# A change to a kernel

A Trainium2 kernel in Tile for eight cores. Each change is traced through the code before it is run; then its result is given, and at the end why.

## The kernel

This version passes the check below.

~~~python
import numpy as np
import ml_dtypes
import concourse.bass as bass
import concourse.tile as tile
from concourse import mybir
F32 = mybir.dt.float32
F32R = mybir.dt.float32r
F16 = mybir.dt.float16
BF = mybir.dt.bfloat16
ACTF = mybir.ActivationFunctionType
ALU = mybir.AluOpType
AX = mybir.AxisListType
NB = 4
D = 256
S = 256
EPS = 1e-5
def input_shard_spec():
    mesh = ("core_a", "core_b", "hbm")
    return {"x": (mesh, None, None), "cond_1024": (mesh, None)}
def _tables():
    inv = 1.0 / (10000.0 ** (np.arange(0, 16, 2, dtype=np.float32) / 16.0))
    t = np.arange(S, dtype=np.float32)
    f = np.outer(inv.astype(np.float32), t).astype(np.float32)
    cos, sin = np.cos(f), np.sin(f)
    cos16 = np.concatenate([cos, cos], 0)
    sin16 = np.concatenate([sin, -sin], 0)
    rope = np.stack([np.tile(cos16, (8, 1)), np.tile(sin16, (8, 1))], 1)
    p = np.arange(128)
    odd = (p % 32) // 16
    mask = np.zeros((128, 4), np.float32)
    mask[:, 0] = odd == 0
    mask[:, 1] = odd == 1
    mask[:, 2] = (p % 32 == 16) | (p % 32 == 17)
    mask[:, 3] = (p % 32 == 0) | (p % 32 == 1)
    ident = np.eye(128, dtype=np.float32)
    swap = ident[(p // 16) * 16 + (p % 16 + 8) % 16]
    mats = np.stack([ident] + [m * (odd == e)[None, :] for e in range(2) for m in (ident, swap)], 1)
    return rope.astype(np.float32), mask, mats
def kernel(tc: tile.TileContext, ins: dict, outs: list) -> None:
    nc = tc.nc
    rope_np, mask_np, mats_np = _tables()
    rope_d = nc.inline_tensor(np.ascontiguousarray(rope_np), name="rope_tab")
    mask_d = nc.inline_tensor(np.ascontiguousarray(mask_np), name="mask_tab")
    mats_d = nc.inline_tensor(np.ascontiguousarray(mats_np).astype(ml_dtypes.bfloat16), name="mats_tab")
    import contextlib
    with contextlib.ExitStack() as es:
        cp = es.enter_context(tc.sbuf_pool(name="const", bufs=1))
        wk_ = es.enter_context(tc.sbuf_pool(name="work", bufs=2))
        w12 = es.enter_context(tc.sbuf_pool(name="work12", bufs=12))
        w3 = es.enter_context(tc.sbuf_pool(name="work3", bufs=3))
        w4 = es.enter_context(tc.sbuf_pool(name="work4", bufs=4))
        w1b = es.enter_context(tc.sbuf_pool(name="work1", bufs=1))
        pg = es.enter_context(tc.psum_pool(name="pg", bufs=3))
        po = es.enter_context(tc.psum_pool(name="po", bufs=1))
        ps1 = es.enter_context(tc.psum_pool(name="ps1", bufs=2))
        ps2 = es.enter_context(tc.psum_pool(name="ps2", bufs=2))
        def const(shape, dt, name):
            return cp.tile(shape, dt, name=name)
        def g(shape, dt, name):
            return pg.tile(shape, dt, name=name, tag="g")
        V, A, P, T = nc.vector, nc.scalar, nc.gpsimd, nc.tensor
        warm = const([128, 512], BF, "warm")
        V.memset(warm[:], 0.0)
        def wtile(name, kc, n):
            return const([128, kc, n], BF, name)
        def wload(t, name, eng):
            eng.dma_start(out=t[:], in_=ins[name][:, :].rearrange("(c p) o -> p c o", p=128))
        xs = const([128, 2 * NB, D], BF, "xs")
        mats = const([128, 5, 128], BF, "mats")
        ident = mats[:, 0, :]
        mask = const([128, 4], F32, "mask")
        rope = const([128, 2, S], F32, "rope")
        w1 = [wtile(f"w1_{n}", 2, 256) for n in range(2)]
        w2 = [wtile(f"w2_{n}", 2, 512) for n in range(2)]
        wq, wk, wv, wo = (wtile(n, 2, 256) for n in ("wq", "wk", "wv", "wo"))
        wg, wu = (wtile(n, 2, 1024) for n in ("wg", "wu"))
        wd = wtile("wd", 8, 256)
        wgn, wbn, wpn = (wtile(n, 2, 256) for n in ("wgn", "wbn", "wpn"))
        wqkv = const([128, 2, 3, D], BF, "wqkv")
        bqkv = const([128, 2, 3], BF, "bqkv")
        R0 = const([10, D], BF, "R0")
        R1 = const([11, D], BF, "R1")
        def xload(eng, b):
            eng.dma_start(out=xs[:, 2 * b:2 * b + 2, :], in_=ins["x"][b].rearrange("(q p) d -> p q d", p=128))
        def rload(eng, R, k, name, n=1):
            eng.dma_start(out=R[k:k + n, :], in_=ins[name][:].rearrange("(k d) -> k d", k=n))
        nc.sync.dma_start(out=R0[0:4, :], in_=ins["cond_1024"][:, :])
        rload(nc.scalar, R0, 4, "L0_cond_t1_b1")
        nc.gpsimd.dma_start(out=mats[:], in_=mats_d[:, :, :])
        wload(w1[0], "L0_cond_t1_w1", nc.sync)
        xload(nc.scalar, 0)
        rload(nc.gpsimd, R0, 5, "L0_cond_t1_b2", 2)
        rload(nc.scalar, R0, 7, "L0_cond_w_norm1")
        rload(nc.gpsimd, R0, 8, "L0_cond_bq")
        rload(nc.gpsimd, R0, 9, "L0_cond_bk")
        wload(wq, "L0_cond_wq", nc.sync)
        wload(w2[0], "L0_cond_t1_w2", nc.sync)
        wload(wk, "L0_cond_wk", nc.scalar)
        nc.gpsimd.dma_start(out=mask[:], in_=mask_d[:, :])
        nc.scalar.dma_start(out=rope[:], in_=rope_d[:, :, :])
        wload(wv, "L0_cond_wv", nc.sync)
        for b in range(1, NB):
            xload(nc.sync, b)
        R1ROWS = {}
        k = 0
        for nm, n in (("L0_cond_t2_b1", 1), ("L0_cond_t2_b2", 2), ("L0_cond_w_norm2", 1), ("L0_cond_bv", 1), ("L0_cond_bo", 1),
                      ("L1_cond_ln_g", 1), ("L1_cond_ln_b", 1), ("L1_cond_bg", 1), ("L1_cond_bb", 1), ("L1_cond_bp", 1)):
            R1ROWS[nm[8:]] = k
            rload(nc.gpsimd, R1, k, nm, n)
            k += n
        wload(wo, "L0_cond_wo", nc.sync)
        wload(w1[1], "L0_cond_t2_w1", nc.sync)
        wload(w2[1], "L0_cond_t2_w2", nc.sync)
        wload(wg, "L0_cond_w_gate", nc.sync)
        wload(wu, "L0_cond_w_up", nc.sync)
        wload(wd, "L0_cond_w_down", nc.sync)
        nc.sync.dma_start(out=wqkv[:], in_=ins["L1_cond_Wqkv"][:, :].rearrange("(c p j) i -> p c j i", p=128, j=3))
        wload(wgn, "L1_cond_Wg", nc.sync)
        wload(wbn, "L1_cond_Wb", nc.sync)
        wload(wpn, "L1_cond_Wp", nc.sync)
        nc.gpsimd.dma_start(out=bqkv[:], in_=ins["L1_cond_bqkv"][:].rearrange("(c p j) -> p c j", p=128, j=3))
        nhalf = const([128, 2], F32, "nhalf")
        V.memset(nhalf[:], -0.5)
        def rstd(out, var):
            V.tensor_scalar(out=out, in0=var, scalar1=EPS, scalar2=None, op0=ALU.add)
            P.tensor_tensor(out=out, in0=out, in1=nhalf[:, 0:1], op=ALU.pow)
        ones = const([1, 128], BF, "ones")
        V.memset(ones[:], 1.0)
        msts = []
        for i in range(2):
            m = const([128, 2, 4, 64], BF, f"mst{i}")
            P.memset(m[:], 0.0)
            msts.append(m)
        vxs = []
        for i in range(NB):
            vx = const([128, 2, 16, 18], F16, f"vx{i}")
            P.memset(vx[:], 1.0)
            vxs.append(vx)
        ident16 = const([128, 128], F16, "ident16")
        matr = const([128, 5, 128], F32R, "matr")
        identr = matr[:, 0, :]
        RT0 = const([128, 2, 10], BF, "RT0")
        RT1 = const([128, 2, 11], BF, "RT1")
        def cols(R, RT, n):
            pr = g([128, 2, 12], BF, "pr")
            for c in range(2):
                T.transpose(pr[:, c, 0:n], R[:, 128 * c:128 * c + 128], ident[0:n, 0:n])
            V.tensor_copy(out=RT[:], in_=pr[:, :, 0:n])
        cols(R0, RT0, 10)
        cT = RT0[:, :, 0:4]
        b1 = [RT0[:, :, 4], None]
        b2 = [RT0[:, :, 5:7], None]
        wn = [RT0[:, :, 7], None]
        bq, bk = RT0[:, :, 8], RT0[:, :, 9]
        def r1c(nm):
            return RT1[:, :, R1ROWS[nm]]
        def to_r(src, nm, eng, perm=False):
            t = const([128, 2, 256], F32R, nm)
            if not perm:
                if eng is A:
                    A.copy(out=t[:], in_=src[:])
                else:
                    eng.tensor_copy(out=t[:], in_=src[:])
            else:
                o = t[:].rearrange("p c (h t e) -> p (c h) t e", t=2, e=8)
                s_ = src[:].rearrange("p c (h t e) -> p (c h) t e", t=2, e=8)
                for k in range(2):
                    eng.tensor_copy(out=o[:, :, k, :], in_=s_[:, :, 1 - k, :])
            return t
        r1 = const([128, 8], F32, "r1")
        sq = const([128, 8], F32, "sq")
        dhi = const([128, 8, 128], BF, "dhi")
        dlo = const([128, 8, 128], BF, "dlo")
        def stat0(b):
            stat0a(b)
            stat0b(b)
        def stat0a(b):
            t0 = 2 * b
            for t in (t0, t0 + 1):
                junk = wk_.tile([128, D], F32, name="junk")
                A.activation(junk[:], xs[:, t, :], ACTF.Square, accum_out=sq[:, t:t + 1])
            V.tensor_scalar(out=r1[:, t0:t0 + 2], in0=sq[:, t0:t0 + 2], scalar1=1.0 / D, scalar2=EPS, op0=ALU.mult, op1=ALU.add)
            P.tensor_tensor(out=r1[:, t0:t0 + 2], in0=r1[:, t0:t0 + 2], in1=nhalf[:, 0:2], op=ALU.pow)
        def stat0b(b):
            for t in (2 * b, 2 * b + 1):
                V.tensor_scalar(out=dhi[:, t, :], in0=ident, scalar1=r1[:, t:t + 1], scalar2=None, op0=ALU.mult)
                V.scalar_tensor_tensor(out=dlo[:, t, :], in0=ident, scalar=r1[:, t:t + 1], in1=dhi[:, t, :], op0=ALU.mult, op1=ALU.subtract)
        stat0(0)
        V.tensor_copy(out=matr[:], in_=mats[:])
        wq_r = to_r(wq, "wq_r", A)
        wk_r = to_r(wk, "wk_r", A)
        wv_r = to_r(wv, "wv_r", A)
        bcol = const([128, 2, 2], F32, "bcol")
        for i, bb_ in enumerate((bq, bk)):
            V.tensor_copy(out=bcol[:, i, :], in_=bb_)
        ada = []
        def cond0(n):
            z = g([128, 2, NB], F32, f"z{n}")
            for oc in range(2):
                for kc in range(2):
                    T.matmul(z[:, oc, :], w1[n][:, kc, 128 * oc:128 * oc + 128], cT[:, kc, :], start=kc == 0, stop=kc == 1)
            z2 = const([128, 2, NB], F32, f"z2{n}")
            V.tensor_tensor(out=z2[:], in0=z[:], in1=b1[n].unsqueeze(2).to_broadcast([128, 2, NB]), op=ALU.add)
            th = const([128, 2, NB], F32, f"th{n}")
            A.activation(th[:], z2[:], ACTF.Tanh, scale=0.5)
            yield
            h2 = const([128, 2, NB], F32, f"h2{n}")
            V.scalar_tensor_tensor(out=h2[:], in0=th[:], scalar=1.0, in1=z2[:], op0=ALU.add, op1=ALU.mult)
            hh = const([128, 2, 2, NB], BF, f"hh{n}")
            h3 = const([128, 2, NB], F32, f"h3{n}")
            V.tensor_copy(out=hh[:, :, 0, :], in_=h2[:])
            V.tensor_tensor(out=h3[:], in0=h2[:], in1=hh[:, :, 0, :], op=ALU.subtract)
            V.tensor_copy(out=hh[:, :, 1, :], in_=h3[:])
            yield
            ss = g([128, 4, NB], F32, f"ss{n}")
            for oc in range(4):
                for j, (kc, hl) in enumerate([(0, 0), (0, 1), (1, 0), (1, 1)]):
                    T.matmul(ss[:, oc, :], w2[n][:, kc, 128 * oc:128 * oc + 128], hh[:, kc, hl, :], start=j == 0, stop=j == 3)
            sb = const([128, 4, NB], F32, f"sb{n}")
            for k in range(2):
                V.scalar_tensor_tensor(out=sb[:, 2 * k:2 * k + 2, :], in0=ss[:, 2 * k:2 * k + 2, :], scalar=0.5, in1=b2[n][:, :, k].unsqueeze(2).to_broadcast([128, 2, NB]), op0=ALU.mult, op1=ALU.add)
            a = const([128, 2, NB], F32, f"a{n}")
            V.scalar_tensor_tensor(out=a[:], in0=sb[:, 0:2, :], scalar=1.0, in1=wn[n].unsqueeze(2).to_broadcast([128, 2, NB]), op0=ALU.add, op1=ALU.mult)
            ada.append((a, sb))
            yield
        for _ in cond0(0):
            pass
        def fold_row(bias_cols, w, brow, nm):
            pr = g([1, D], F32, nm + "p")
            T.matmul(pr[:], bias_cols[:, 0:1], w[:, 0, :], start=True, stop=False)
            T.matmul(pr[:], bias_cols[:, 1:2], w[:, 1, :], start=False, stop=False)
            T.matmul(pr[:], ident[0:11, brow:brow + 1], R1[:], start=False, stop=True)
            row = const([1, D], F16, nm)
            V.tensor_copy(out=row[:], in_=pr[:])
            return row
        rows_ = {}
        def prep_l0():
            cols(R1, RT1, 11)
            b1[1] = r1c("t2_b1")
            k = R1ROWS["t2_b2"]
            b2[1] = RT1[:, :, k:k + 2]
            wn[1] = r1c("w_norm2")
            P.tensor_copy(out=ident16[:], in_=ident)
            yield
            yield from cond0(1)
            rows_[0] = fold_row(r1c("bv"), wo, R1ROWS["bo"], "row0")
            yield
        L1 = {}
        def prep_l1():
            def tr(src_fn, nm, eng, scale=None):
                dst = const([128, 2, 256], BF, nm)
                pt = g([128, 2, 256], BF, nm + "p")
                for kc in range(2):
                    for oc in range(2):
                        T.transpose(pt[:, kc, 128 * oc:128 * oc + 128], src_fn(oc)[:, 128 * kc:128 * kc + 128], ident)
                if scale is not None:
                    V.tensor_scalar(out=dst[:], in0=pt[:], scalar1=scale, scalar2=None, op0=ALU.mult)
                elif eng is A:
                    A.copy(out=dst[:], in_=pt[:])
                else:
                    V.tensor_copy(out=dst[:], in_=pt[:])
                return dst
            for j, nm in enumerate(("wqT", "wkT", "wvT")):
                L1[nm] = tr(lambda oc, j=j: wqkv[:, oc, j, :], nm, A)
                yield
            L1["wpT"] = tr(lambda oc: wpn[:, oc, :], "wpT", V, 1.0 / 16.0)
            yield
            wgT = tr(lambda oc: wgn[:, oc, :], "wgT", A)
            yield
            wbT = tr(lambda oc: wbn[:, oc, :], "wbT", A)
            yield
            gp = g([128, 2, 2, NB], F32, "gp")
            for i, w in enumerate((wgT, wbT)):
                for oc in range(2):
                    for kc in range(2):
                        T.matmul(gp[:, i, oc, :], w[:, kc, 128 * oc:128 * oc + 128], cT[:, kc, :], start=kc == 0, stop=kc == 1)
            def bc(nm):
                return r1c(nm).unsqueeze(2).to_broadcast([128, 2, NB])
            gb = const([128, 2, 2, NB], F32, "gb")
            V.tensor_tensor(out=gb[:, 0], in0=gp[:, 0], in1=bc("bg"), op=ALU.add)
            V.tensor_tensor(out=gb[:, 1], in0=gp[:, 1], in1=bc("bb"), op=ALU.add)
            Ac = const([128, 2, NB], F32, "Ac")
            Bc = const([128, 2, NB], F32, "Bc")
            V.tensor_tensor(out=Ac[:], in0=gb[:, 0], in1=bc("ln_g"), op=ALU.mult)
            V.tensor_tensor(out=Bc[:], in0=gb[:, 0], in1=bc("ln_b"), op=ALU.mult)
            V.tensor_tensor(out=Bc[:], in0=Bc[:], in1=gb[:, 1], op=ALU.add)
            L1["A"], L1["B"] = Ac, Bc
            yield
            def sel(nm):
                k = R1ROWS[nm]
                return ident[0:11, k:k + 1].to_broadcast([11, 128])
            lnp = g([128, 2, D], F32, "lnp")
            for i, nm in enumerate(("ln_g", "ln_b")):
                T.matmul(lnp[:, i, :], sel(nm), R1[:], start=True, stop=True)
            lnb = const([128, 2, D], F32, "lnb")
            A.copy(out=lnb[:], in_=lnp[:])
            At = const([128, NB, D], F32, "At")
            Bt = const([128, NB, D], F32, "Bt")
            L1["At"], L1["Bt"] = At, Bt
            for b in range(NB):
                pb = g([128, 2, D], F32, "pb")
                for i, (w, nm) in enumerate(((wgT, "bg"), (wbT, "bb"))):
                    for kc in range(2):
                        T.matmul(pb[:, i, :], cT[:, kc, b:b + 1].to_broadcast([128, 128]), w[:, kc, :], start=kc == 0, stop=False)
                    T.matmul(pb[:, i, :], sel(nm), R1[:], start=False, stop=True)
                gbt = wk_.tile([128, 2, D], F32, name="gbt")
                A.copy(out=gbt[:], in_=pb[:])
                P.tensor_tensor(out=At[:, b, :], in0=gbt[:, 0, :], in1=lnb[:, 0, :], op=ALU.mult)
                P.tensor_tensor(out=Bt[:, b, :], in0=gbt[:, 0, :], in1=lnb[:, 1, :], op=ALU.mult)
                P.tensor_tensor(out=Bt[:, b, :], in0=gbt[:, 1, :], in1=Bt[:, b, :], op=ALU.add)
                yield
            L1["row"] = fold_row(bqkv[:, :, 2], L1["wpT"], R1ROWS["bp"], "row1")
            qb = const([128, 2, 2], F32, "qb")
            for i in range(2):
                V.tensor_copy(out=qb[:, i, :], in_=bqkv[:, :, i])
            L1["qb"] = qb
            yield
        WARM = 0
        st8 = {}
        def s1_pair(l, b, c, qt, rp):
            u = st8[l, b]
            if ("negm", c) not in u:
                u["negm", c] = wk_.tile([128, 2, 4, 2], F32, name="negm")
            mms, fins = [], []
            for r in (2 * rp, 2 * rp + 1):
                s1 = ps1.tile([128, 2, S], F32, name="s1")
                for _ in range(WARM):
                    T.matmul(s1[:].rearrange("p a b -> p (a b)"), warm[:, 0:128], warm[:], start=True, stop=True)
                mms.append([lambda r=r, f=f, s1=s1: T.matmul(s1[:, f, :], u["qm"][32 * r:32 * r + 32, c, 1 - f, 128 * qt:128 * qt + 128],
                                                            u["ka"][32 * r:32 * r + 32, c, 1 - f, :], start=True, stop=True) for f in range(2)])
                fins.append(lambda r=r, s1=s1: V.tensor_reduce(out=u["negm", c][:, qt, r, :], in_=s1[:], axis=AX.X, op=ALU.max, negate=True))
            return mms, fins
        def mx_split(l, b, c):
            u = st8[l, b]
            mst, negm = msts[c], u["negm", c]
            V.tensor_copy(out=mst[:, :, :, 0:34:33], in_=negm[:])
            V.tensor_tensor(out=mst[:, :, :, 2:36:33], in0=negm[:], in1=mst[:, :, :, 0:34:33], op=ALU.subtract)
        def mx_qa(l, b, c):
            u = st8[l, b]
            mst = msts[c]
            mT = g([128, 2, S], F32, "mT")
            idq = identr if l == 0 else ident
            for e in range(2):
                T.matmul(mT[:, e, :], idq, u["qm"][:, c, e, :], start=True, stop=False)
                for qt in range(2):
                    T.matmul(mT[:, e, 128 * qt:128 * qt + 128], mst[:, qt, :, :].rearrange("p r (k f) -> p f (r k)", f=2)[:, 1 - e, :],
                             ident, start=False, stop=qt == 1)
            qa = wk_.tile([128, 2, S], F32R if l == 0 else BF, name=f"qa{l}")
            A.copy(out=qa[:], in_=mT[:])
            u["qa", c] = qa
        def s2_pair(l, b, c, kc, rp):
            u = st8[l, b]
            qa = u["qa", c]
            mms, fins = [], []
            for r in (2 * rp, 2 * rp + 1):
                s2 = ps2.tile([128, 2, S], F32, name="s2")
                mms.append([lambda r=r, e=e, s2=s2: T.matmul(s2[:, e, :], u["ka"][32 * r:32 * r + 32, c, e, 128 * kc:128 * kc + 128],
                                                            qa[32 * r:32 * r + 32, e, :], start=True, stop=True) for e in range(2)])
                def fin(r=r, s2=s2):
                    pt = w12.tile([128, 2, S], F16, name="pt")
                    A.activation(pt[:], s2[:], ACTF.Exp, scale=0.25 if l == 0 else 1.0)
                    u["pt", r, kc] = pt
                fins.append(fin)
            return mms, fins
        def pv_pair(l, b, c, rp):
            u = st8[l, b]
            if rp == 0:
                u["O"] = po.tile([128, 2, 8, 18], F32, name="O")
            O = u["O"]
            for r in (2 * rp, 2 * rp + 1):
                for e in range(2):
                    h = 2 * r + e
                    for qt in range(2):
                        for kc in range(2):
                            T.matmul(O[:, qt, h, 0:17], u["pt", r, kc][:, e, 128 * qt:128 * qt + 128],
                                     u["vx"][:, kc, 8 * c + h, 0:17], start=kc == 0, stop=kc == 1)
            if rp == 1:
                if c == 0:
                    u["at"] = wk_.tile([128, 2, D], F16, name="at")
                rz = wk_.tile([128, 2, 8], F32, name="rz")
                V.reciprocal(out=rz[:], in_=O[:, :, :, 16])
                V.tensor_tensor(out=u["at"][:, :, 128 * c:128 * c + 128].rearrange("p q (h d) -> p q h d", d=16),
                                in0=O[:, :, :, 0:16], in1=rz[:].unsqueeze(3).to_broadcast([128, 2, 8, 16]), op=ALU.mult)
        def attn_T(l, b):
            at = st8[l, b]["at"]
            aT = wk_.tile([128, 2, S], F16, name="aT")
            pT = g([128, 2, S], F16, "pT")
            for fc in range(2):
                for qt in range(2):
                    T.transpose(pT[:, fc, 128 * qt:128 * qt + 128], at[:, qt, 128 * fc:128 * fc + 128], ident16[:])
            A.copy(out=aT[:], in_=pT[:])
            st8[l, b]["aT"] = aT
        x1 = const([128, 8, D], F32, "x1")
        def out_proj(aT, w, row):
            wp = g([128, 2, D], F32, "wp")
            for qt in range(2):
                for kc in range(2):
                    T.matmul(wp[:, qt, :], aT[:, kc, 128 * qt:128 * qt + 128], w[:, kc, :], start=kc == 0, stop=False)
                T.matmul(wp[:, qt, :], ones[:], row[:], start=False, stop=True)
            return wp
        def l0_pre(b):
            a, sb = ada[0]
            px = g([128, 2, S], F32, "px")
            for fc in range(2):
                for qt in range(2):
                    t = 2 * b + qt
                    T.matmul(px[:, fc, 128 * qt:128 * qt + 128], xs[:, t, 128 * fc:128 * fc + 128], dhi[:, t, :], start=True, stop=False)
                    T.matmul(px[:, fc, 128 * qt:128 * qt + 128], xs[:, t, 128 * fc:128 * fc + 128], dlo[:, t, :], start=False, stop=True)
            nx = wk_.tile([128, 2, S], F32R, name="nx")
            for fc in range(2):
                A.activation(nx[:, fc, :], px[:, fc, :], ACTF.Identity, scale=a[:, fc, b:b + 1], bias=sb[:, 2 + fc, b:b + 1])
            yield
            tts = []
            for i, w in enumerate((wq_r, wk_r)):
                pq = g([128, 2, S], F32, "pq")
                for oc in range(2):
                    for kc in range(2):
                        T.matmul(pq[:, oc, :], w[:, kc, 128 * oc:128 * oc + 128], nx[:, kc, :], start=kc == 0, stop=kc == 1)
                tt = wk_.tile([128, 2, 2, S], F32R, name="tt")
                for j in range(2):
                    for oc in range(2):
                        V.scalar_tensor_tensor(out=tt[:, j, oc, :], in0=pq[:, oc, :], scalar=bcol[:, i, oc:oc + 1], in1=rope[:, j, :], op0=ALU.add, op1=ALU.mult)
                tts.append(tt)
                yield
            qk = []
            for i in range(2):
                m = (w3 if i else wk_).tile([128, 2, 2, S], F32R, name=f"qkm{i}")
                for e in range(2):
                    pm = g([128, 2, S], F32, "pm")
                    for j in range(2):
                        T.matmul(pm[:], matr[:, 1 + 2 * e + j, :], tts[i][:, j, :, :], start=j == 0, stop=j == 1)
                    if i == 0:
                        A.copy(out=m[:, :, e, :], in_=pm[:])
                    else:
                        A.activation(m[:, :, e, :], pm[:], ACTF.Identity, bias=mask[:, 2 + e:3 + e])
                qk.append(m)
                yield
            pv = g([128, 2, D], F32, "pv")
            for qt in range(2):
                for kc in range(2):
                    T.matmul(pv[:, qt, :], nx[:, kc, 128 * qt:128 * qt + 128], wv_r[:, kc, :], start=kc == 0, stop=kc == 1)
            vx = vxs[b]
            A.copy(out=vx[:, :, :, 0:16], in_=pv[:].rearrange("p q (h d) -> p q h d", d=16))
            st8[0, b] = dict(qm=qk[0], ka=qk[1], vx=vx)
            yield
        def l0_post(b):
            attn_T(0, b)
            yield
            aT = st8[0, b]["aT"]
            wp = g([128, 2, D], F32, "wp")
            for qt in range(2):
                T.matmul(wp[:, qt, :], ident, xs[:, 2 * b + qt, :], start=True, stop=False)
                for kc in range(2):
                    T.matmul(wp[:, qt, :], aT[:, kc, 128 * qt:128 * qt + 128], wo[:, kc, :], start=False, stop=False)
                T.matmul(wp[:, qt, :], ones[:], rows_[0][:], start=False, stop=True)
            A.copy(out=x1[:, 2 * b:2 * b + 2, :], in_=wp[:])
            sq2 = wk_.tile([128, 2], F32, name="sq2")
            for qt in range(2):
                junk = wk_.tile([128, D], F32, name="junk")
                A.activation(junk[:], x1[:, 2 * b + qt, :], ACTF.Square, accum_out=sq2[:, qt:qt + 1])
            P.tensor_scalar(out=sq2[:], in0=sq2[:], scalar1=1.0 / D, scalar2=EPS, op0=ALU.mult, op1=ALU.add)
            P.tensor_tensor(out=sq2[:], in0=sq2[:], in1=nhalf[:], op=ALU.pow)
            xn = wk_.tile([128, 2, D], F16, name="xn2")
            for qt in range(2):
                P.tensor_scalar(out=xn[:, qt, :], in0=x1[:, 2 * b + qt, :], scalar1=sq2[:, qt:qt + 1], scalar2=None, op0=ALU.mult)
            st8[0, b]["xn"] = xn
            yield
        def transposed(xn, dst, off, a, s_):
            pT = g([128, 2, S], F16, "pT")
            for fc in range(2):
                for qt in range(2):
                    T.transpose(pT[:, fc, 128 * qt:128 * qt + 128], xn[:, qt, 128 * fc:128 * fc + 128], ident16[:])
            for fc in range(2):
                A.activation(dst[:, fc, off:off + 256], pT[:, fc, :], ACTF.Identity, scale=a[fc], bias=s_[fc])
        def ffn(b):
            a, sb = ada[1]
            n2 = wk_.tile([128, 2, S], F16, name="n2")
            transposed(st8[0, b]["xn"], n2, 0, [a[:, fc, b:b + 1] for fc in range(2)], [sb[:, 2 + fc, b:b + 1] for fc in range(2)])
            yield "gelu"
            gu = wk_.tile([128, 8, S], BF, name="gu")
            gts = []
            for f in range(0, 8, 2):
                pgt = g([128, 2, S], F32, "pgt")
                for k in range(2):
                    for kc in range(2):
                        T.matmul(pgt[:, k, :], wg[:, kc, 128 * (f + k):128 * (f + k) + 128], n2[:, kc, :], start=kc == 0, stop=kc == 1)
                gt = w4.tile([128, 2, S], F16, name="gt")
                A.activation(gt[:], pgt[:], ACTF.Gelu)
                gts.append(gt)
            yield
            for f in range(0, 8, 2):
                pu = g([128, 2, S], F32, "pu")
                for k in range(2):
                    for kc in range(2):
                        T.matmul(pu[:, k, :], wu[:, kc, 128 * (f + k):128 * (f + k) + 128], n2[:, kc, :], start=kc == 0, stop=kc == 1)
                V.tensor_tensor(out=gu[:, f:f + 2, :], in0=pu[:], in1=gts[f // 2][:], op=ALU.mult)
                if f % 4 == 2:
                    yield
            pd = g([128, 2, D], F32, "pd")
            for qt in range(2):
                for f in range(8):
                    T.matmul(pd[:, qt, :], gu[:, f, 128 * qt:128 * qt + 128], wd[:, f, :], start=f == 0, stop=f == 7)
            V.tensor_tensor(out=x1[:, 2 * b:2 * b + 2, :], in0=pd[:], in1=x1[:, 2 * b:2 * b + 2, :], op=ALU.add)
            yield
        def ln_stats(src, t):
            mv = wk_.tile([128, 2, 2], F32, name="mv")
            for qt in range(2):
                st = wk_.tile([128, 6], F32, name="st")
                V.bn_stats(out=st[:], in_=src[:, t + qt, :])
                V.bn_aggr(out=mv[:, qt, :], in_=st[:])
            P.tensor_scalar(out=mv[:, :, 1], in0=mv[:, :, 1], scalar1=EPS, scalar2=None, op0=ALU.add)
            P.tensor_tensor(out=mv[:, :, 1], in0=mv[:, :, 1], in1=nhalf[:], op=ALU.pow)
            return mv
        def l1_pre(b):
            xn = wk_.tile([128, 2, D], F16, name="xn")
            mv = ln_stats(x1, 2 * b)
            for qt in range(2):
                P.tensor_scalar(out=xn[:, qt, :], in0=x1[:, 2 * b + qt, :], scalar1=mv[:, qt, 0:1], scalar2=mv[:, qt, 1:2], op0=ALU.subtract, op1=ALU.mult)
            yield
            yield
            hT = wk_.tile([128, 2, S], F16, name="hT")
            transposed(xn, hT, 0, [L1["A"][:, fc, b:b + 1] for fc in range(2)], [L1["B"][:, fc, b:b + 1] for fc in range(2)])
            yield
            fulls = []
            for i, w in enumerate((L1["wqT"], L1["wkT"])):
                pq = g([128, 2, S], F32, "pq")
                for oc in range(2):
                    for kc in range(2):
                        T.matmul(pq[:, oc, :], w[:, kc, 128 * oc:128 * oc + 128], hT[:, kc, :], start=kc == 0, stop=kc == 1)
                full = wk_.tile([128, 2, S], BF, name=f"qkf{i}")
                for oc in range(2):
                    A.activation(full[:, oc, :], pq[:, oc, :], ACTF.Identity, bias=L1["qb"][:, i, oc:oc + 1])
                fulls.append(full)
            yield
            pv = g([128, 2, D], F32, "pv")
            for qt in range(2):
                for kc in range(2):
                    T.matmul(pv[:, qt, :], hT[:, kc, 128 * qt:128 * qt + 128], L1["wvT"][:, kc, :], start=kc == 0, stop=kc == 1)
            vx = vxs[b]
            A.copy(out=vx[:, :, :, 0:16], in_=pv[:].rearrange("p q (h d) -> p q h d", d=16))
            qk = []
            for i in range(2):
                m = (w3 if i else wk_).tile([128, 2, 2, S], BF, name=f"qkb{i}")
                for e in range(2):
                    if i == 0:
                        V.tensor_scalar(out=m[:, :, e, :], in0=fulls[i][:], scalar1=mask[:, e:e + 1], scalar2=None, op0=ALU.mult)
                    else:
                        V.tensor_scalar(out=m[:, :, e, :], in0=fulls[i][:], scalar1=mask[:, e:e + 1], scalar2=mask[:, 2 + e:3 + e], op0=ALU.mult, op1=ALU.add)
                qk.append(m)
            st8[1, b] = dict(qm=qk[0], ka=qk[1], vx=vx)
            yield
        def l1_post(b):
            last = b == NB - 1
            attn_T(1, b)
            yield
            wp = out_proj(st8[1, b]["aT"], L1["wpT"], L1["row"])
            h1 = wk_.tile([128, 2, D], F32, name="h1")
            V.tensor_tensor(out=h1[:], in0=wp[:], in1=x1[:, 2 * b:2 * b + 2, :], op=ALU.add)
            yield
            mine = wk_.tile([128, 2, D], BF, name="mine")
            mv = ln_stats(h1, 0)
            for qt in range(2):
                u = wk_.tile([128, D], F32, name="u")
                w_ = wk_.tile([128, D], F32, name="w_")
                P.tensor_tensor(out=u[:], in0=h1[:, qt, :], in1=L1["Bt"][:, b, :], op=ALU.add)
                if last:
                    V.scalar_tensor_tensor(out=w_[:], in0=h1[:, qt, :], scalar=mv[:, qt, 0:1], in1=L1["At"][:, b, :], op0=ALU.subtract, op1=ALU.mult)
                    V.scalar_tensor_tensor(out=mine[:, qt, :], in0=w_[:], scalar=mv[:, qt, 1:2], in1=u[:], op0=ALU.mult, op1=ALU.add)
                else:
                    P.tensor_scalar(out=w_[:], in0=h1[:, qt, :], scalar1=mv[:, qt, 0:1], scalar2=mv[:, qt, 1:2], op0=ALU.subtract, op1=ALU.mult)
                    P.tensor_tensor(out=w_[:], in0=w_[:], in1=L1["At"][:, b, :], op=ALU.mult)
                    P.tensor_tensor(out=mine[:, qt, :], in0=w_[:], in1=u[:], op=ALU.add)
            ev = w1b.tile([128, 8, 2 * D], BF, name="every")
            with tc.collective(replica_groups=[list(range(8))], shared_outs=[ev[:]], sems=1) as cc:
                (recv,) = cc.sems
                inc = cc.remote_dma_broadcast_einops(ev[:], mine[:].rearrange("p q d -> p (q d)"), remote_sem=recv, repeat="R p f -> S p R f")
                cc.wait_inc(recv, inc, acquire=[ev[:]])
            ov = outs[0][:, :, :].rearrange("(r b) (q p) d -> b q p r d", b=NB, p=128)
            for qt in range(2):
                nc.sync.dma_start(out=ov[b, qt], in_=ev[:, :, D * qt:D * qt + D])
            yield
        def late_stats():
            for b in range(1, NB):
                stat0a(b)
                yield
                stat0b(b)
        units = [(l, b, c) for l in range(2) for b in range(NB) for c in range(2)]
        fill = [
            ("st", 0, None, late_stats), ("pl0", 1, None, prep_l0), ("pre01", 2, None, lambda: l0_pre(1)), ("pl1", 6, None, prep_l1),
            ("pre02", 10, None, lambda: l0_pre(2)), ("pre03", 18, None, lambda: l0_pre(3)),
        ]
        for b in range(NB):
            fill.append((f"post0{b}", 0, 2 * b + 2, lambda b=b: l0_post(b)))
            fill.append((f"ffn{b}", 0, f"post0{b}", lambda b=b: ffn(b)))
            fill.append((f"pre1{b}", 8 * b + 24, f"ffn{b}", lambda b=b: l1_pre(b)))
            if b < NB - 1:
                fill.append((f"post1{b}", 0, 2 * b + 10, lambda b=b: l1_post(b)))
        ready = {"post0": 3, "ffn": 0, "pre": 0}
        for _ in l0_pre(0):
            pass
        LAG = 6
        N = len(units) * 4
        def main():
            live, started, over = [], set(), {}
            h = 0
            pvq = []
            pv_done = 0
            qa_next = 0
            split_done = 0
            left = []
            gs = 0
            gelu_at = -9
            busy = False
            while h < N or pvq or live:
                for f in fill:
                    nm, st, need, fn = f
                    if nm in started or gs < st:
                        continue
                    if isinstance(need, int) and pv_done < need:
                        continue
                    if isinstance(need, str) and (need not in over or gs < over[need] + (2 if need[:4] == "post" else 1)):
                        continue
                    if nm[:3] == "ffn" and busy:
                        continue
                    started.add(nm)
                    if nm[:3] == "ffn":
                        busy = True
                    live.append([nm, fn()])
                u1 = gs // 4
                if gs < N and gs % 8 == 0 and gs:
                    nm = f"pre{units[u1][0]}{units[u1][1]}"
                    while nm not in over:
                        assert nm in started, nm
                        f = [f for f in live if f[0] == nm][0]
                        for _ in f[1]:
                            pass
                        live.remove(f)
                        over[nm] = gs
                n2 = 0
                if gs != gelu_at and h < N and h // 4 < qa_next and (gs >= N or h // 4 <= u1 - 1):
                    n2 = 1
                    if gs - LAG > h and gs % 2 and (h + 1) // 4 < qa_next:
                        n2 = 2
                sec = []
                for k in range(n2):
                    if h < N:
                        j = h % 4
                        sec.append(s2_pair(*units[h // 4], j // 2, j % 2))
                        if j >= 2:
                            pvq.append((gs + 1, h // 4, j - 2))
                        last_rp = j % 2
                        h += 1
                fst = None
                if gs < N:
                    if gs % 4 == 0:
                        left = [(0, 0), (0, 1), (1, 0), (1, 1)]
                    pick = next((x for x in left if sec and x[1] != (h - len(sec)) % 2), left[0])
                    left.remove(pick)
                    fst = s1_pair(*units[u1], *pick)
                both = ([fst] if fst else []) + sec[:1]
                for k in range(2):
                    for mms, _ in both:
                        for m in mms:
                            m[k]()
                for mms, _ in sec[1:]:
                    for k in range(2):
                        for m in mms:
                            m[k]()
                for _, fins in both + sec[1:]:
                    for fn in fins:
                        fn()
                if gs < N and gs % 4 == 3:
                    mx_split(*units[u1])
                    split_done = u1 + 1
                elif qa_next < split_done and qa_next <= h // 4 + 1:
                    mx_qa(*units[qa_next])
                    qa_next += 1
                while pvq and pvq[0][0] <= gs:
                    _, u, rp = pvq.pop(0)
                    pv_pair(*units[u], rp)
                    if rp == 1:
                        pv_done = u + 1
                for f in list(live):
                    try:
                        if next(f[1]) == "gelu":
                            gelu_at = gs + 1
                    except StopIteration:
                        live.remove(f)
                        over[f[0]] = gs
                        if f[0][:3] == "ffn":
                            busy = False
                gs += 1
            assert len(started) == len(fill)
        with tc.manual_schedule(engines={mybir.EngineType.PE, mybir.EngineType.Activation, mybir.EngineType.DVE}):
            main()
            for _ in l1_post(3):
                pass
~~~

## The check

Each version is built for the chip and then run in the instruction-level simulator with its race detector on. The run must end, and the outputs must be finite and agree with the reference within bounds. A version can fail by a data race, a semaphore race, a deadlock, NaN or inf, wrong values, a read of memory that it has not written, or a refusal by the build. The simulator fills memory that was never written with NaN and refuses most reads of bytes that still belong to an earlier tile. Tile gives a tile its slot at its first write; tiles of one tag take their slots in the order in which the code first writes them, while other ready work may be reordered; a deadlock over slots is found when the kernel is built.

## Change 1, to the kernel above

~~~diff
--- before.py
+++ after.py
@@ -91,8 +91,8 @@
         xload(nc.scalar, 0)
         rload(nc.gpsimd, R0, 5, "L0_cond_t1_b2", 2)
         rload(nc.scalar, R0, 7, "L0_cond_w_norm1")
-        rload(nc.gpsimd, R0, 8, "L0_cond_bq")
-        rload(nc.gpsimd, R0, 9, "L0_cond_bk")
+        rload(nc.scalar, R0, 8, "L0_cond_bq")
+        rload(nc.scalar, R0, 9, "L0_cond_bk")
         wload(wq, "L0_cond_wq", nc.sync)
         wload(w2[0], "L0_cond_t1_w2", nc.sync)
         wload(wk, "L0_cond_wk", nc.scalar)
@@ -101,14 +101,14 @@
         wload(wv, "L0_cond_wv", nc.sync)
         for b in range(1, NB):
             xload(nc.sync, b)
+        wload(wo, "L0_cond_wo", nc.sync)
         R1ROWS = {}
         k = 0
         for nm, n in (("L0_cond_t2_b1", 1), ("L0_cond_t2_b2", 2), ("L0_cond_w_norm2", 1), ("L0_cond_bv", 1), ("L0_cond_bo", 1),
                       ("L1_cond_ln_g", 1), ("L1_cond_ln_b", 1), ("L1_cond_bg", 1), ("L1_cond_bb", 1), ("L1_cond_bp", 1)):
             R1ROWS[nm[8:]] = k
-            rload(nc.gpsimd, R1, k, nm, n)
+            rload(nc.sync, R1, k, nm, n)
             k += n
-        wload(wo, "L0_cond_wo", nc.sync)
         wload(w1[1], "L0_cond_t2_w1", nc.sync)
         wload(w2[1], "L0_cond_t2_w2", nc.sync)
         wload(wg, "L0_cond_w_gate", nc.sync)
@@ -129,12 +129,12 @@
         msts = []
         for i in range(2):
             m = const([128, 2, 4, 64], BF, f"mst{i}")
-            P.memset(m[:], 0.0)
+            V.memset(m[:], 0.0)
             msts.append(m)
         vxs = []
         for i in range(NB):
             vx = const([128, 2, 16, 18], F16, f"vx{i}")
-            P.memset(vx[:], 1.0)
+            V.memset(vx[:], 1.0)
             vxs.append(vx)
         ident16 = const([128, 128], F16, "ident16")
         matr = const([128, 5, 128], F32R, "matr")
@@ -410,30 +410,32 @@
             for fc in range(2):
                 A.activation(nx[:, fc, :], px[:, fc, :], ACTF.Identity, scale=a[:, fc, b:b + 1], bias=sb[:, 2 + fc, b:b + 1])
             yield
+            qk = [(w3 if i else wk_).tile([128, 2, 2, S], F32R, name=f"qkm{i}") for i in range(2)]
             tts = []
-            for i, w in enumerate((wq_r, wk_r)):
+            for oc in range(2):
                 pq = g([128, 2, S], F32, "pq")
-                for oc in range(2):
+                tt = wk_.tile([128, 2, 2, S], F32R, name="tt")
+                for i, w in enumerate((wq_r, wk_r)):
                     for kc in range(2):
-                        T.matmul(pq[:, oc, :], w[:, kc, 128 * oc:128 * oc + 128], nx[:, kc, :], start=kc == 0, stop=kc == 1)
-                tt = wk_.tile([128, 2, 2, S], F32R, name="tt")
-                for j in range(2):
-                    for oc in range(2):
-                        V.scalar_tensor_tensor(out=tt[:, j, oc, :], in0=pq[:, oc, :], scalar=bcol[:, i, oc:oc + 1], in1=rope[:, j, :], op0=ALU.add, op1=ALU.mult)
+                        T.matmul(pq[:, i, :], w[:, kc, 128 * oc:128 * oc + 128], nx[:, kc, :], start=kc == 0, stop=kc == 1)
+                    for j in range(2):
+                        V.scalar_tensor_tensor(out=tt[:, i, j, :], in0=pq[:, i, :], scalar=bcol[:, i, oc:oc + 1], in1=rope[:, j, :], op0=ALU.add, op1=ALU.mult)
                 tts.append(tt)
                 yield
-            qk = []
-            for i in range(2):
-                m = (w3 if i else wk_).tile([128, 2, 2, S], F32R, name=f"qkm{i}")
-                for e in range(2):
+            for oc in range(2):
+                for i in range(2):
                     pm = g([128, 2, S], F32, "pm")
-                    for j in range(2):
-                        T.matmul(pm[:], matr[:, 1 + 2 * e + j, :], tts[i][:, j, :, :], start=j == 0, stop=j == 1)
+                    for e in range(2):
+                        for j in range(2):
+                            T.matmul(pm[:, e, :], matr[:, 1 + 2 * e + j, :], tts[oc][:, i, j, :], start=j == 0, stop=j == 1)
                     if i == 0:
-                        A.copy(out=m[:, :, e, :], in_=pm[:])
+                        A.copy(out=qk[i][:, oc, :, :], in_=pm[:])
+                    elif b == 0:
+                        A.activation(qk[i][:, oc, 0, :], pm[:, 0, :], ACTF.Identity, bias=mask[:, 2:3])
+                        V.tensor_scalar(out=qk[i][:, oc, 1, :], in0=pm[:, 1, :], scalar1=mask[:, 3:4], scalar2=None, op0=ALU.add)
                     else:
-                        A.activation(m[:, :, e, :], pm[:], ACTF.Identity, bias=mask[:, 2 + e:3 + e])
-                qk.append(m)
+                        for e in range(2):
+                            A.activation(qk[i][:, oc, e, :], pm[:, e, :], ACTF.Identity, bias=mask[:, 2 + e:3 + e])
                 yield
             pv = g([128, 2, D], F32, "pv")
             for qt in range(2):
@@ -487,6 +489,8 @@
                 gt = w4.tile([128, 2, S], F16, name="gt")
                 A.activation(gt[:], pgt[:], ACTF.Gelu)
                 gts.append(gt)
+                if f == 2:
+                    yield "gelu"
             yield
             for f in range(0, 8, 2):
                 pu = g([128, 2, S], F32, "pu")
@@ -570,7 +574,7 @@
                     P.tensor_scalar(out=w_[:], in0=h1[:, qt, :], scalar1=mv[:, qt, 0:1], scalar2=mv[:, qt, 1:2], op0=ALU.subtract, op1=ALU.mult)
                     P.tensor_tensor(out=w_[:], in0=w_[:], in1=L1["At"][:, b, :], op=ALU.mult)
                     P.tensor_tensor(out=mine[:, qt, :], in0=w_[:], in1=u[:], op=ALU.add)
-            ev = w1b.tile([128, 8, 2 * D], BF, name="every")
+            ev = wk_.tile([128, 8, 2 * D], BF, name="every")
             with tc.collective(replica_groups=[list(range(8))], shared_outs=[ev[:]], sems=1) as cc:
                 (recv,) = cc.sems
                 inc = cc.remote_dma_broadcast_einops(ev[:], mine[:].rearrange("p q d -> p (q d)"), remote_sem=recv, repeat="R p f -> S p R f")
~~~

### Trace

1. The diff, hunk by hunk.
 - `R0` rows 8 and 9 load through `nc.scalar`, not `nc.gpsimd`.
 - The `wo` load moves ahead of the `R1` rows, and those ten loads go to `nc.sync`.
 - The memsets of `mst0..1` and `vx0..3` go from `P` to `V`.
 - `l0_pre`: the `qkm0`/`qkm1` handles are made early. `pq`, `tt` and `pm` are regrouped by `oc`, and for b = 0 one half of `qkm1` is written by `V.tensor_scalar`.
 - `ffn` gains a second `yield "gelu"` after f == 2.
 - `every` moves from `w1b` (one slot) to `wk_` (two slots).

2. Loads. Could the move to HWDGE add a cast, which the Trainium skill's DMA page ties to GpSimd? `R0` and `R1` are BF. The same `rload` already brings `L0_cond_t1_b1` and `L0_cond_w_norm1` over `nc.scalar`, and the weights reach BF tiles over `nc.sync`. The dtype of each moved vector is not printed, so a cast on one of them cannot be excluded by a line, but nothing points to one. Rows stay 0; 1–2; 3; 4; 5; 6..10, eleven in all, and `R1ROWS` is computed as before. `cols` reads each R tile after these writes, which Tile tracks.

3. Memsets. `V.memset` on F16 and BF in SBUF is legal: `warm` is BF and done the same way. Column 16 of `vx` must be 1.0 for the row sum in `O[:, :, :, 16]`. The later `A.copy` writes only `0:16`, so the ones survive. `mst` is zeroed before `mx_split` writes into it, on the same tile.

4. Regrouped arithmetic. Before, `tts[i][:, j, oc, :]` held (pq of i, oc + bcol[i, oc]) × rope[j]. Now `tts[oc][:, i, j, :]` holds the same value with scalar `bcol[:, i, oc:oc + 1]`. First trip, oc 0, i 0: `pq[:, 0, :]` takes `wq_r` columns 0..127. Last trip, oc 1, i 1: `pq[:, 1, :]` takes `wk_r` columns 128..255 and bias `bcol[:, 1, 1:2]`. `pm[:, e, :]` sums j = 0, 1 with `matr[:, 1 + 2 * e + j, :]`, and lands at `qk[i][:, oc, e, :]`. That is the old `m[:, oc, e, :]`. Both tiles get all four (oc, e) blocks. Values agree.

5. PSUM. `pq` is 2·256·4 = 2048 bytes, one bank. Does the `start` for i = 1 hurt i = 0? The skill's PSUM page says a first matmul clears bits over the bank but not data, and the i = 0 group has already ended, so its finished sums remain. In `pm`, e = 0 ends before e = 1 starts. VectorE reads `pq[:, 0, :]` while TensorE would write `pq[:, 1, :]`: same bank, one tile, so Tile serializes the two engines. For b = 0, ScalarE reads `pm[:, 0, :]` and VectorE reads `pm[:, 1, :]`, again serialized by bank. The waits run forward in program order (PE i0, DVE i0, PE i1, DVE i1), hence no cycle.

6. New operand. `V.tensor_scalar` takes one PSUM input, an F32 `[128, 1]` scalar `mask[:, 3:4]`, and writes F32R SBUF. VectorE already writes F32R in `tt`. Mask column 3 equals the old `2 + e` with e = 1.

7. Slots of `qkm0` (2) and `qkm1` (3). The handles come early, but the slot comes at first write, still in the fourth step of `l0_pre`. `pre02` starts at gs 10, so that write is at gs 13. The last reader of `qkm0` for b = 0 is `mx_qa` of unit 1 at gs 8. `pre03` starts at 18 and writes at 21, after `mx_qa` of unit 3 at 16. For `qkm1`, b = 3 takes the slot of b = 0, whose last `s2_pair` (h = 7) is at gs 12. `tt` has two live tiles per b and two slots, the next pair coming after both are read.

8. The added yield lengthens `ffn` from 6 to 7 calls. Does `assert nm in started` fail, or does anything overtake? h starts at gs 5. Unit 1 ends with `pv_done` 2 at gs 13. `post00` runs at 14..16, `ffn0` at 18..24, `pre10` from 25, ending at 30 before the check at 32.
 Two skipped s2 steps (19, 20) leave h = 14 at gs 21; 21 − 6 = 15 > 14, so two pairs are issued and h becomes 16.
 `ffn1` runs 27..33, `pre11` starts at 34 (check 40). At 28 and 29 h stays 22, then goes 23, 25, 26, 28, back to lag 6.
 `ffn2` runs 37..43, `pre12` starts at 44 (check 48, where the remainder is drained). `ffn3` runs 44..50, `pre13` starts at 51 (check 56). Every name is started in time.

9. Side effects of that lag. `mst[c]` is overwritten by `mx_split` of unit u+2 at gs 4u+11. `mx_qa(u)` needs `qa_next <= h // 4 + 1`: at gs 20 h is 14, so unit 4 passes; at gs 28 h is 22, so unit 6 passes; at gs 32 h is 26, so unit 7 passes. Each precedes the overwrite by seven steps. `pt`: around gs 33 and 34 the live count is 8 for unit 6 plus 2 for unit 7, 10 of 12, and then `pv_pair` frees them. No slot cycle.

10. Space. `every` is 8·512·2 = 8192 bytes, now twice. Constants: large tiles 83,712, small ones padded to 32 bytes 992, together 84,704. `wk_` without `every`: 36,064 × 2 = 72,128. `pt` 12,288; `w3` 3 × 6,144 = 18,432; `gt` 4,096; `every` 16,384. Total 208,032 against about 208 KiB. It fits by about 4,800 bytes; the empty `work1` pool takes none.

11. Two `every` slots. Could a peer write a slot that is still being stored? Use b = 2 takes the slot of b = 0, whose output DMAs read it. The tile is in `shared_outs`, and Tile's collective has ready signals that peers wait for, with its own `recv` waited by `cc.wait_inc(..., acquire=[ev[:]])`. Adjacent collectives now use different bytes, and `mine` already had two slots. The internals of semaphore reuse between two collectives in flight are not printed.

12. Weighing. No fault follows from the printed lines. The riskiest new access is the remote write into the second `every` slot while the first is still being stored, closed by `shared_outs=[ev[:]]` with the acquire on `recv`. Next are the tight space total and the unseen dtypes. The forecast is a pass.

Verdict before the run: it passes the check (chance of passing: 87 in 100).

### Result

The version produced NaN or inf.

~~~text
concourse.bass_interp.WorkerFailure: Worker process crashed during simulation: 1 (exit code 1), 2 (exit code 1), 3 (exit code 1), 4 (exit code 1), 5 (exit code 1), 6 (exit code 1), 7 (exit code 1), 8 (exit code 1)
Worker 1 raised bass_rust.NonfiniteError: rz_1929 has 4048 nonfinite elements, 12.353515625%
(The other workers' errors are in this exception's `raised`, and on stderr.)
~~~

## Trying a fix

`rz_1929` has 4048 bad elements, 12.353515625% of 32768, the size of `rz` broadcast to [128, 2, 8, 16]: 253 distinct reciprocals, likely of zero sums. `u["pt", r, kc]` omits `c`. The yield added after `f == 2` skips `s2_pair` at gs 28 and 29. Catching up, gs 33 issues both last pairs of unit 6, (0, 3, 0). At gs 34 unit 7's first pair, in the same dictionary, replaces `pt` for r 0 and 1, kc 0, before `pv_pair` reads unit 6. Four heads then mix halves of two softmaxes; where both halves underflow, the sum is 0, about a quarter of 1024 rows. Units 10 and 11 repeat it at gs 49 and 50. One repair is to keep both units' handles; adding `c` to the key does so without changing the order.

~~~diff
--- before.py
+++ after.py
@@ -360,5 +360,5 @@
                     pt = w12.tile([128, 2, S], F16, name="pt")
                     A.activation(pt[:], s2[:], ACTF.Exp, scale=0.25 if l == 0 else 1.0)
-                    u["pt", r, kc] = pt
+                    u["pt", c, r, kc] = pt
                 fins.append(fin)
             return mms, fins
@@ -373,5 +373,5 @@
                     for qt in range(2):
                         for kc in range(2):
-                            T.matmul(O[:, qt, h, 0:17], u["pt", r, kc][:, e, 128 * qt:128 * qt + 128],
+                            T.matmul(O[:, qt, h, 0:17], u["pt", c, r, kc][:, e, 128 * qt:128 * qt + 128],
                                      u["vx"][:, kc, 8 * c + h, 0:17], start=kc == 0, stop=kc == 1)
             if rp == 1:
~~~

Each unit's `pv_pair` now reads the tiles its own `s2_pair` wrote, for every b, c and layer. The overwritten tiles live longer: at gs 34 and gs 50 eight of one unit plus two of the next are held, 10 of 12 slots, and their reads come in the same step, so no slot cycle follows. Space is unchanged. The `mst` and `qa` orders hold. What remains is a fault the NaN hid, chiefly the two-slot `every` collectives at the end. Chance of passing: 88 in 100.

The patched version passed the check.

The run confirms that keying `pt` by `c` cures the fault. It adds no order and gives up nothing of the change; the patched version was not run on a chip. That the bad sums were zero is not shown. The cause blames the added yield for skipping at "gs 28 and 29"; it causes only 29. It also omits gs 43, where unit 9's pair for r 2 and 3, kc 0, comes before unit 8's second `pv_pair`; the same key mends it.

## Why change 1 failed

A tile handle kept in a Python dict must survive until its consumer looks it up. The code gives (l, b, 0) and (l, b, 1) one dict, `st8[l, b]`. In the first kernel the catch-up pairs of ffn1, ffn2 and ffn3 were j = 2, 3 of units 5, 7 and 9, and the following unit had another dict. A chip would be harmed too: the emitted matmuls read the wrong tiles.

The trace in hindsight. Step 8 derived the right counts, "then goes 23, 25, 26, 28", but tested them only against `assert nm in started`. Step 9 came to the very place, "around gs 33 and 34 the live count is 8 for unit 6 plus 2 for unit 7, 10 of 12, and then `pv_pair` frees them". It counted slots and assumed that `pv_pair` would read the tiles of its own unit. The key `u["pt", r, kc]`, the `fin` loop standing before the `while pvq` loop, and `(gs + 1, h // 4, j - 2)` would have shown the overwrite.

Step 9's `mst` finding holds on recount. Step 12's "No fault follows from the printed lines" is false. Its "riskiest new access", the remote write into the second `every` slot, was not the fault either: the patched version keeps both slots and passes. The trace named no second fault.

To carry over. When a change shifts the pace of a hand-written software pipeline, check every Python dict key that hands a tile between stages: replay the shifted steps and see whether the next unit rewrites the key before the consumer looks it up. Slot counts and tracked dependencies do not cover a handle that names the wrong tile.
